# A change to a kernel

A Trainium2 kernel in raw Bass. Each change is traced through the code before it is run; then its result is given, and at the end why.

## The inputs

From the reference program:

~~~python
kernel_name = 'mk_seq_postln_d1_jaxref_r4_711e97'
~~~

The reference program's inputs, by name, type and shape:

~~~text
L0_attn_x: float32 [2, 2048, 256]
L0_attn_Wq: float32 [256, 512]
L0_attn_Wk: float32 [256, 512]
L0_attn_Wv: float32 [256, 256]
L0_attn_Wo: float32 [256, 256]
L0_attn_lambda_q1: float32 [16]
L0_attn_lambda_k1: float32 [16]
L0_attn_lambda_q2: float32 [16]
L0_attn_lambda_k2: float32 [16]
L0_attn_gamma: float32 [256]
L0_attn_beta: float32 [256]
L0_ffn_rn_g: float32 [256]
L0_ffn_rn_b: float32 [256]
L0_ffn_router_w: float32 [8, 256]
L0_ffn_router_b: float32 [8]
L0_ffn_ln_g: float32 [8, 256]
L0_ffn_ln_b: float32 [8, 256]
L0_ffn_w1: float32 [8, 256, 1024]
L0_ffn_b1: float32 [8, 1024]
L0_ffn_w2: float32 [8, 1024, 256]
L0_ffn_b2: float32 [8, 256]
~~~

## The kernel

This version passes the check below. Parts that the changes do not touch are left out, as marked.

~~~python
import math
from contextlib import ExitStack
import concourse.bass as bass
from concourse import mybir
ALU = mybir.AluOpType
ACT = mybir.ActivationFunctionType
AX = mybir.AxisListType
F32 = mybir.dt.float32
F16 = mybir.dt.float16
I32 = mybir.dt.int32
P = 128
TC = 512
TPC = TC // P
EPS = 1e-5
HD = 16
UNITS = 4
# ... lines 17 to 25 left out
def diff_attention_moe(nc, x, Wq, Wk, Wv, Wo, lq1, lk1, lq2, lk2, gamma, beta, rn_g, rn_b,
                       router_w, router_b, ln_g, ln_b, w1, b1, w2, b2, out):
    NB, S, D = x.shape
    T = NB * S
    KD = D // P
    E, _, I = w1.shape
    IC = I // P
    G = D // HD // 2
    CH = S // TC
    KB = S // P
    NT = T // P
# ... lines 37 to 42 left out
    x1d = nc.dram_tensor("x1", (T + P, D), F32, kind="Internal").ap()
    combd = nc.dram_tensor("expert_shares", (T * E, 1), F32, kind="Internal").ap()
    xhd = nc.dram_tensor("xh", (T, D), F32, kind="Internal").ap()
    xbd = nc.dram_tensor("x_shifted", (NCH, P, TPC, D), F32, kind="Internal").ap()
    TS = P
    USED = (2 * T + E * (TS - 1)) // TS
    NTL = USED + USED % 2
    with ExitStack() as top:
        ident = top.enter_context(nc.sbuf_tensor("ident", [P, P], F32))
        wo = top.enter_context(nc.sbuf_tensor("wo", [P, KD, D], F32))
# ... lines 53 to 58 left out
        lg = top.enter_context(nc.sbuf_tensor("lg", [P, NT, E], F32))
        first_heads = top.enter_context(nc.sbuf_tensor("first_heads", [P, G, 2 * P], F32))
        W2 = top.enter_context(nc.sbuf_tensor("W2", [P, E, IC, D], F32))
        with ExitStack() as held:
            values = held.enter_context(nc.sbuf_tensor("values", [P, NB * G, KB, 2 * HD], F32))
            Q = [held.enter_context(nc.sbuf_tensor(f"Q{i}", [P, CH, 2, TC], F16)) for i in range(2)]
            K = [held.enter_context(nc.sbuf_tensor(f"K{i}", [P, 2, S], F16)) for i in range(2)]
            V = [held.enter_context(nc.sbuf_tensor(f"V{i}", [P, KB, 2, 32], F32)) for i in range(2)]
# ... lines 67 to 69 left out
        W1 = top.enter_context(nc.sbuf_tensor("W1", [P, E, KD, I], F32))
        b1c = top.enter_context(nc.sbuf_tensor("b1c", [P, E, IC], F32))
        b2s = top.enter_context(nc.sbuf_tensor("b2s", [P, E, D], F32))
        owner_i = top.enter_context(nc.sbuf_tensor("owner_i", [P, NTL], I32))
        routes = top.enter_context(nc.sbuf_tensor("routes", [P, NTL, 3], I32))
        ln_cols = top.enter_context(nc.sbuf_tensor("ln_cols", [P, 2, E, KD], F32))
# ... lines 76 to 78 left out
def opener(nc, ctx):
    return (lambda n, s, d: ctx.enter_context(nc.sbuf_tensor(n, s, d)),
            lambda n, s, d: ctx.enter_context(nc.psum_tensor(n, s, d)),
            lambda n: ctx.enter_context(nc.semaphore(n)))
def stage_project(nc, a):
# ... lines 84 to 90 left out
    MC = 2 * D // P
# ... lines 92 to 94 left out
    with ExitStack() as ctx:
        sb, ps, sem = opener(nc, ctx)
# ... lines 97 to 110 left out
        pxT = [ps(f"pxT{i}", [P, TC], F32) for i in range(KD)]
        pj = [ps(f"pj{i}", [P, TC], F32) for i in range(4)]
        pv = [ps(f"pv{i}", [P, 2, D], F32) for i in range(2)]
# ... lines 114 to 250 left out
        def _(pe):
            def turn_x(n):
# ... lines 253 to 255 left out
                for k in range(KD):
                    for j in range(TPC):
                        mm = nc.tensor.transpose(pxT[k][:, j * P:(j + 1) * P], xs[:, j, k * P:(k + 1) * P], ident[:])
                mm.then_inc(x_turned, 1)
            def times_wv(n, tiles):
                for j in tiles:
                    if n >= 1 and j % 2 == 0:
                        pe.wait_ge(values_ready, TPC * (n - 1) + j + 2)
                    for k in range(KD):
                        mm = nc.tensor.matmul(pv[j // 2][:, j % 2, :], xT[n % 2][:, k, j * P:(j + 1) * P], wv[:, k, :],
                                              start=(k == 0), stop=(k == KD - 1), skip_group_check=True)
                    if j % 2 == 1:
                        mm.then_inc(v_ready, 1)
# ... lines 269 to 271 left out
            for m in range(2):
                mm = nc.tensor.transpose(pj[2][0:1, m * P:(m + 1) * P], w_peak[:, m:m + 1], ident[:])
            mm.then_inc(peaks_turned, 1)
# ... lines 275 to 283 left out
            for n in range(NC):
                pe.wait_ge(xT_ready, KD * (n + 1))
                for i in range(ITEMS):
# ... lines 287 to 290 left out
                    for k in range(KD):
                        mm = nc.tensor.matmul(pj[i % 4][:], wqk[:, k, i // MC, (i % MC) * P:(i % MC + 1) * P],
                                              xT[n % 2][:, k, :], start=(k == 0), stop=(k == KD - 1))
                    mm.then_inc(proj_ready, 1)
# ... lines 295 to 332 left out
def stage_attend(nc, a):
    qd, kd, md, od, values, Q, K, V = (a[n] for n in ("qd", "kd", "md", "od", "values", "Q", "K", "V"))
    NB, CH, G, KB, S = (a[n] for n in ("NB", "CH", "G", "KB", "S"))
# ... lines 336 to 343 left out
    RING = 4 * UNITS
    KC = S // TC
    SCALE = HD ** -0.5 * 2.0 ** (-2 * LIFT)
    with ExitStack() as ctx:
        sb, ps, sem = opener(nc, ctx)
        probs = sb("probs", [P, RING, TC], F32)
        att = [sb(f"att{i}", [P, TC], F32) for i in range(2)]
        half_max = [sb(f"half_max{i}", [P, 2, 2, TPC, KC], F32) for i in range(2)]
# ... lines 352 to 355 left out
        scores = ps("scores", [P, 2, 2, TC], F32)
        banks = [ps(f"bank{i}", [P, TC], F32) for i in range(4)]
# ... lines 358 to 375 left out
        for lc in range(RC):
# ... lines 377 to 396 left out
        def _(sp):
# ... lines 398 to 420 left out
            def pair(it):
# ... lines 422 to 427 left out
                for lc in range(RC):
# ... lines 429 to 432 left out
                    if lc == CH + 2:
                        sp.dma_start(W2[:, bass.ds(it, 1)].rearrange("p o c d -> p (o c) d"),
# ... lines 435 to 453 left out
        def _(pool):
            def copy_v(p, g):
                nc.gpsimd.tensor_copy(V[p][:, :, :, 0:HD], values[:, bass.ds(g, 1), :, :]
# ... lines 457 to 484 left out
        def _(pe):
            def score_pair(item, lc, at_pair):
# ... lines 487 to 489 left out
                for h in range(2):
                    r = slice(HALF * h, HALF * h + KR)
                    mm = nc.tensor.matmul(scores[:, b, h, :], Q[p][r, c, up, t * P:(t + 1) * P],
                                          K[p][r, up, kc * TC:(kc + 1) * TC], start=True, stop=True)
                mm.then_inc(scores_ready[b], 1)
            for i in range(AHEAD):
                for b in range(2):
                    score_pair(i, i // KB, i % KB * 2 + b)
            def scores_of(base, ls, u, attended=None):
                i = 4 * ls + u
                p, c, kb = ls % RS // (CH * KB), ls % RS // KB % CH, ls % KB
                if tile_after[i] == "attended":
                    pe.wait_ge(att_copied, attended + 1)
                elif tile_after[i] is not None:
                    pe.wait_ge(exp_done, base + tile_after[i] + 1)
                r = slice(HALF * (u % 2), HALF * (u % 2) + KM)
                nc.tensor.matmul(banks[tile_bank[i]][:], K[p][r, u // 2, kb * P:(kb + 1) * P],
                                 Q[p][r, c, u // 2, :], start=True, stop=True).then_inc(scoresT_ready, 1)
            pe.wait_ge(max_loaded[0], MXD + 1)
            for ls in range(LAG):
                for u in range(UNITS):
                    scores_of(0, ls, u)
            with pe.Fori(0, PAIRS) as it:
                for lc in range(RC):
                    for kb in range(KB):
                        j = lc * KB + kb
                        ahead = (j + AHEAD) % RS
                        item = it * RS + j + AHEAD
                        if ahead == CH * KB:
                            pe.wait_ge(qk_loaded[1], QKD * (it + 1))
                        if ahead == 0:
                            pe.wait_ge(qk_loaded[0], QKD * (it + 1))
                        if kb == KB - LAG:
                            pe.wait_ge(max_loaded[(lc + 1) % 2], MXD * (it * CH + (lc + 1) // 2 + 1) + 1)
                        def weigh(s, part):
                            wp, wk = s // KB // CH, s % KB
                            if part == 0:
                                if wk == 0:
                                    pe.wait_ge(exp_done, it * 4 * RS + att_after[s // KB] + 1)
                                else:
                                    pe.wait_ge(exp_done, it * 4 * RS + 4 * s + 4)
                                if s % (CH * KB) == 0:
                                    pe.wait_ge(v_copied, 2 * it + wp + 1)
                            for u in range(UNITS):
                                q = slice(TC // 2 * part, TC // 2 * (part + 1))
                                mm = nc.tensor.matmul(banks[att_bank[s // KB]][32 * u:32 * u + 32, q], V[wp][:, wk, u // 2, :],
                                                      probs[:, 4 * s % RING + u, q],
                                                      start=(wk == 0 and part == 0), stop=(wk == KB - 1), skip_group_check=True)
                            if part == 1:
                                mm.then_inc(pv_done, 1)
                        weigh(j, 0)
                        score_pair(item, ahead // KB, ahead % KB * 2)
                        for u in range(2):
                            scores_of(it * 4 * RS, j + LAG, u, it * RC + lc)
                        weigh(j, 1)
                        score_pair(item, ahead // KB, ahead % KB * 2 + 1)
                        for u in range(2, 4):
                            scores_of(it * 4 * RS, j + LAG, u, it * RC + lc)
        @block.scalar
        def _(act):
            def exps(base, ls):
                for u in range(UNITS):
                    i = 4 * ls + u
                    act.wait_ge(scoresT_ready, base + i + 1)
                    nc.scalar.activation(probs[:, i % RING, :], banks[tile_bank[i]][:], ACT.Exp,
                                         scale=SCALE).then_inc(exp_done, 1)
            def copy_att(it, lc):
                act.wait_ge(pv_done, it * RS + (lc + 1) * KB + 1)
                act.wait_ge(att_stored[lc % 2], 16 * (it * CH + lc // 2) + 1)
                nc.scalar.copy(att[lc % 2][:], banks[att_bank[lc]][:]).then_inc(att_copied, 1)
            for ls in range(LAG):
                exps(0, ls)
            with act.Fori(0, PAIRS) as it:
                for j in range(RS):
                    act.wait_ge(pv_done, it * RS + max(j, 1))
                    exps(it * 4 * RS, j + LAG)
                    if j % KB == KB - 1:
                        copy_att(it, j // KB)
        @block.vector
        def _(dve):
            def maxima(item, lc, i, between=None):
                for b in range(2):
                    if b == 1 and between is not None:
                        between()
                    up, t, kc = (2 * i + b) // 16, (2 * i + b) // KC % TPC, (2 * i + b) % KC
                    dve.wait_ge(scores_ready[b], item + 1)
                    nc.vector.tensor_reduce(half_max[lc % 2][:, :, up, t, kc], scores[:, b], AX.X, ALU.max
                                            ).then_inc(max_done[b], 1)
            def take_maxima(items, lc):
                dve.wait_ge(max_done[1], items + 1)
                dve.sem_inc(gate_dve, 1)
                nc.vector.tensor_reduce(row_max[:], half_max[lc % 2][:].rearrange("p h u t k -> p (h u t) k"),
                                        AX.X, ALU.max).then_inc(row_max_ready, 1)
            def turn_maxima(done, lc, loaded):
                dve.wait_ge(max_parts_ready, done)
                dve.wait_ge(max_loaded[lc % 2], loaded + 1)
                dve.sem_inc(gate_dve, 1)
                nc.vector.transpose(max_blocks[lc % 2][:], max_parts[:].rearrange("p s i -> p (s i)")
                                    ).then_inc(max_blocks_ready, 1)
            for i in range(AHEAD):
                between = None
                if i == KB:
                    between = lambda: take_maxima(KB, 0)
                if i == KB + 1:
                    between = lambda: turn_maxima(1, 0, 0)
                maxima(i, i // KB, i % KB, between)
            with dve.Fori(0, PAIRS) as it:
                for lc in range(RC):
                    for kb in range(KB):
                        ahead = (lc * KB + kb + AHEAD) % RS
                        item = it * RS + lc * KB + kb + AHEAD
                        between = None
                        if kb == CUT:
                            between = lambda: take_maxima(it * RS + (lc + 2) * KB, lc + 1)
                        if kb == CUT + 1:
                            between = lambda: turn_maxima(it * RC + lc + 2, lc + 1, MXD * (it * CH + (lc + 1) // 2))
                        maxima(item, ahead // KB, ahead % KB, between)
class Chain:
    def __init__(self, eng, sem, base=0):
        self.eng, self.sem, self.base, self.n = eng, sem, base, 0
    def add(self, ins):
        ins.then_inc(self.sem, 1)
        self.n += 1
    def wait(self):
        self.eng.wait_ge(self.sem, self.base + self.n)
def stage_join(nc, a):
    Wo, od, x1d, xhd, xbd = (a[n] for n in ("Wo", "od", "x1d", "xhd", "xbd"))
    wo, gam, lam_in, rw_rows, rg_rows, rn_rows, rb_col, lg, first_heads = (
        a[n] for n in ("wo", "gam", "lam_in", "rw_rows", "rg_rows", "rn_rows", "rb_col", "lg", "first_heads"))
    NB, NT, KD, G, D, E, ident = (a[n] for n in ("NB", "NT", "KD", "G", "D", "E", "ident"))
    NU = G * UNITS
    QUADS = NT // 4
    PAIRS = NT // 2
    CQ = QUADS // NB
    with ExitStack() as ctx:
        sb, ps, sem = opener(nc, ctx)
        lam_mul = sb("lam_mul", [P, 2, HD], F32)
        lam_sum = sb("lam_sum", [P, 2], F32)
        lam_exp = sb("lam_exp", [P, 2], F32)
        lam_neg = sb("lam_neg", [P, 1], F32)
        coef = sb("coef", [P, NU], F32)
        minus_half = sb("minus_half", [P, 4], F32)
        rn_mul = sb("rn_mul", [E, D], F32)
        rn_sum = sb("rn_sum", [E, 1], F32)
        rb_sum = sb("rb_sum", [E, 1], F32)
        rb_diag = sb("rb_diag", [E, E], F32)
        rb_ones = sb("rb_ones", [E, P], F32)
        rw_scaled = sb("rw_scaled", [E, D], F32)
        rw_T = sb("rw_T", [P, KD, E], F32)
        rbias = sb("rbias", [P, E], F32)
        heads = [sb(f"heads{i}", [P, G, TC], F32) for i in range(3)]
        xb = [sb(f"join_xb{i}", [P, TPC, D], F32) for i in range(2)]
        rcp = [sb(f"rcp{i}", [P, 2, NU], F32) for i in range(2)]
        rcc = [sb(f"rcc{i}", [P, 2, NU], F32) for i in range(2)]
        scaled = [sb(f"scaled{i}", [P, 2, NU, HD], F32) for i in range(2)]
        att = [sb(f"join_att{i}", [P, 2, D], F32) for i in range(2)]
        attT = [sb(f"join_attT{i}", [P, 2, D], F32) for i in range(2)]
        zg = [sb(f"zg{i}", [P, 2, D], F32) for i in range(2)]
        z = [sb(f"z{i}", [P, 2, D], F32) for i in range(2)]
        x1 = [sb(f"x1s{i}", [P, TPC, D], F32) for i in range(2)]
        xh = [sb(f"join_xh{i}", [P, TPC, D], F32) for i in range(2)]
        xhT = [sb(f"join_xhT{i}", [P, 2, D], F32) for i in range(2)]
        st0, st1 = ([sb(f"st{n}_{i}", [P, 2, 6], F32) for i in range(2)] for n in range(2))
        mv0, mv1 = ([sb(f"mv{n}_{i}", [P, 2, 2], F32) for i in range(2)] for n in range(2))
        ve0, rs0 = ([sb(f"{n}0_{i}", [P, 2], F32) for i in range(2)] for n in ("ve", "rs"))
        ve1, rs1, nb1 = ([sb(f"{n}1_{i}", [P, 2, 2], F32) for i in range(2)] for n in ("ve", "rs", "nb"))
        neg1 = [sb(f"neg1_{i}", [P, 2], F32) for i in range(2)]
        token_major = ps("token_major", [P, 2, NU, 32], F32)
        turn_a = ps("turn_a", [P, 2, D], F32)
        prod = ps("prod", [P, 2, D], F32)
        turn_x = ps("turn_x", [P, 2, D], F32)
        lgp = ps("lgp", [P, 2, E], F32)
# ... lines 662 to 788 left out
        def _(pe):
            def turn_heads(k):
# ... lines 791 to 795 left out
                for j in range(2):
                    t = (2 * k + j) % TPC
                    source = first_heads if k == 0 else heads[q % 3]
                    for g in range(G):
                        mm = nc.tensor.transpose(token_major[:, j, g * UNITS:(g + 1) * UNITS, :],
                                                 source[:, g, t * P:(t + 1) * P], ident[:])
                mm.then_inc(turned, 1)
            def turn_att(k):
# ... lines 804 to 806 left out
                for j in range(2):
                    for f in range(KD):
                        mm = nc.tensor.transpose(turn_a[:, j, f * P:(f + 1) * P], att[k % 2][:, j, f * P:(f + 1) * P],
                                                 ident[:])
                mm.then_inc(att_turned, 1)
            def turn_xh(k):
# ... lines 813 to 816 left out
                for j in range(2):
                    for f in range(KD):
                        mm = nc.tensor.transpose(turn_x[:, j, f * P:(f + 1) * P],
                                                 xh[q % 2][:, 2 * (k % 2) + j, f * P:(f + 1) * P], ident[:])
                mm.then_inc(xh_turned, 1)
            def times_wo(k):
# ... lines 823 to 825 left out
                for j in range(2):
                    for f in range(KD):
                        mm = nc.tensor.matmul(prod[:, j, :], attT[k % 2][:, j, f * P:(f + 1) * P], wo[:, f, :],
                                              start=(f == 0), stop=(f == KD - 1), skip_group_check=True)
                mm.then_inc(y_ready, 1)
            def times_router(k):
# ... lines 832 to 834 left out
                for j in range(2):
                    for f in range(KD):
                        mm = nc.tensor.matmul(lgp[:, j, :], xhT[k % 2][:, j, f * P:(f + 1) * P], rw_T[:, f, :],
                                              start=(f == 0), stop=(f == KD - 1), skip_group_check=True)
                mm.then_inc(logits_ready, 1)
# ... lines 840 to 958 left out
def stage_route(nc, a):
    lg, ln_g, ln_b, b1, b2, owner_i, routes, ln_cols, b1c, b2s, combd = (
        a[n] for n in ("lg", "ln_g", "ln_b", "b1", "b2", "owner_i", "routes", "ln_cols", "b1c", "b2s", "combd"))
    NT, KD, IC, E, T, TS, NTL, D, ident = (a[n] for n in ("NT", "KD", "IC", "E", "T", "TS", "NTL", "D", "ident"))
    W1, w1 = a["W1"], a["w1"]
    TM = T // TS
    with ExitStack() as ctx:
        sb, ps, sem = opener(nc, ctx)
# ... lines 967 to 1012 left out
        BR = E * IC
        rows = sb("rows", [LR + BR, P], F32)
        counted = ps("counted", [P, NT * E], F32)
        totals = ps("totals", [P, NT * E], F32)
        turned = ps("cols_turned", [P, TC], F32)
        coded = ps("coded", [P, TC], F32)
# ... lines 1019 to 1026 left out
        def _(sp):
# ... lines 1028 to 1030 left out
            for e in range(E):
                sp.dma_start(W1[:, e], w1[e].rearrange("(k p) i -> p k i", p=P)).then_inc(w1_loaded, 16)
# ... lines 1033 to 1055 left out
        def _(act):
# ... lines 1057 to 1060 left out
            nc.scalar.copy(b1c[:].rearrange("p e c -> p (e c)"), turned[:, LR:LR + BR])
        @block.tensor
        def _(pe):
# ... lines 1064 to 1071 left out
            for r in range(2):
                for t in range(NT):
                    pe.wait_ge(hot_ready, 2 * (r * NT + t + 1))
                    mm = nc.tensor.matmul(coded[:, 0:NTL], row_hot[:, r, t, :], tile_hot[:, r, t, :],
                                          start=(r == 0 and t == 0), stop=(r == 1 and t == NT - 1))
            mm.then_inc(coded_ready, 1)
        @block.vector
        def _(dve):
# ... lines 1080 to 1093 left out
            for r, src in ((0, lg), (1, lg2)):
# ... lines 1095 to 1099 left out
                if r == 0:
                    step(nc.vector.scalar_tensor_tensor(lg2[:], hot[0][:], -3.0e38, lg[:], ALU.mult, ALU.add))
            nc.vector.tensor_tensor(both[:], hot[0][:], hot[1][:], ALU.add).then_inc(both_ready, 1)
            nc.vector.tensor_tensor(gap[:], best[1][:], best[0][:], ALU.subtract).then_inc(gap_ready, 1)
            dve.wait_ge(eg_ready, 1)
            step(nc.vector.tensor_scalar(den[:], eg[:], 1.0, None, ALU.add))
            step(nc.vector.reciprocal(share[0][:], den[:]))
            step(nc.vector.tensor_tensor(share[1][:], share[0][:], eg[:], ALU.mult))
            for r in range(2):
                chain.add(nc.vector.tensor_tensor(part_of[r][:], hot[r][:], over_e(share[r][:]), ALU.mult))
            chain.wait()
            nc.vector.tensor_tensor(comb[:], part_of[0][:], part_of[1][:], ALU.add).then_inc(comb_ready, 1)
            dve.wait_ge(counted_ready, 1)
            step(nc.vector.tensor_copy(total[:].rearrange("p t e -> p (t e)"), totals[:]))
            src, d, i = total, 1, 0
            while d < NT:
                chain.add(nc.vector.tensor_copy(run[i][:, 0:d, :], src[:, 0:d, :]))
                step(nc.vector.tensor_tensor(run[i][:, d:NT, :], src[:, d:NT, :], src[:, 0:NT - d, :], ALU.add))
                src, d, i = run[i], 2 * d, 1 - i
            count = src[:, NT - 1, :].rearrange("p (e o) -> p e o", o=1).to_broadcast((P, E, TM))
            step(nc.vector.tensor_tensor(over[:], count, thr[:].rearrange("p (o m) -> p o m", o=1)
                                         .to_broadcast((P, E, TM)), ALU.is_gt))
            step(nc.vector.tensor_reduce(tiles[:], over[:], AX.X, ALU.add))
            end, d, i = tiles, 1, 0
            while d < E:
                chain.add(nc.vector.tensor_copy(ends[i][:, 0:d], end[:, 0:d]))
                step(nc.vector.tensor_tensor(ends[i][:, d:E], end[:, d:E], end[:, 0:E - d], ALU.add))
                end, d, i = ends[i], 2 * d, 1 - i
            step(nc.vector.tensor_tensor(past[:], end[:].rearrange("p (o e) -> p o e", o=1).to_broadcast((P, NTL, E)),
                                         tau[:].rearrange("p (m o) -> p m o", o=1).to_broadcast((P, NTL, E)),
                                         ALU.is_le))
            step(nc.vector.tensor_reduce(owner[:], past[:], AX.X, ALU.add))
            chain.add(nc.vector.tensor_scalar(owner_i[:], owner[:], float(E - 1), None, ALU.min))
            step(nc.vector.tensor_tensor(base[:], end[:], tiles[:], ALU.subtract))
            step(nc.vector.tensor_tensor(place[:], src[:], total[:], ALU.subtract))
            step(nc.vector.scalar_tensor_tensor(place[:], base[:].rearrange("p (o e) -> p o e", o=1)
                                                .to_broadcast((P, NT, E)), float(TS), place[:], ALU.mult, ALU.add))
            step(nc.vector.tensor_tensor(place[:], counted[:].rearrange("p (t e) -> p t e", e=E), place[:], ALU.add))
            for r in range(2):
                chain.add(nc.vector.tensor_tensor(took[r][:], hot[r][:], place[:], ALU.mult))
            chain.wait()
            for r in range(2):
                chain.add(nc.vector.tensor_reduce(slot_f[:, r], took[r][:], AX.X, ALU.add))
            chain.wait()
            step(nc.vector.tensor_copy(slot_i[:], slot_f[:]))
            chain.add(nc.vector.tensor_scalar(place_i[0][:], slot_i[:], TS - 1, None, ALU.bitwise_and))
            step(nc.vector.tensor_scalar(place_i[1][:], slot_i[:], TS.bit_length() - 1, None, ALU.logical_shift_right))
            for i in range(2):
                chain.add(nc.vector.tensor_copy(place_f[i][:], place_i[i][:]))
            chain.wait()
            for r in range(2):
                for t in range(NT):
                    nc.vector.tensor_scalar(row_hot[:, r, t, :], lane[:], place_f[0][:, r, t:t + 1], None, ALU.is_equal
                                            ).then_inc(hot_ready, 1)
                    nc.vector.tensor_scalar(tile_hot[:, r, t, :], lane[:, 0:NTL], place_f[1][:, r, t:t + 1],
                                            token[:, t:t + 1], ALU.is_equal, ALU.mult).then_inc(hot_ready, 1)
            step(nc.vector.tensor_scalar(owner[:], owner[:], float(E - 1), None, ALU.min))
            dve.wait_ge(coded_ready, 1)
            step(nc.vector.tensor_copy(code[:], coded[:, 0:NTL]))
            chain.add(nc.vector.tensor_scalar(above[:], code[:], 0.0, float(T // 2 - 1), ALU.is_gt, ALU.mult))
            chain.add(nc.vector.tensor_scalar(below[:], code[:], 0.0, float(T // 2), ALU.is_lt, ALU.mult))
            step(nc.vector.tensor_scalar(empty[:], code[:], 0.0, spare[:, 0:1], ALU.is_equal, ALU.mult))
            step(nc.vector.tensor_tensor(offset[:], above[:], below[:], ALU.add))
            step(nc.vector.tensor_tensor(goal[0][:], code[:], offset[:], ALU.add))
            chain.add(nc.vector.tensor_tensor(goal[1][:], goal[0][:], empty[:], ALU.add))
            step(nc.vector.scalar_tensor_tensor(goal[2][:], goal[0][:], float(E), owner[:], ALU.mult, ALU.add))
            for i in range(3):
                nc.vector.tensor_copy(routes[:, :, i], goal[i][:])
def stage_experts(nc, a):
    xhd, x1d, combd, W1, W2, b1c, b2s, owner_i, routes, ln_cols = (
        a[n] for n in ("xhd", "x1d", "combd", "W1", "W2", "b1c", "b2s", "owner_i", "routes", "ln_cols"))
    KD, IC, D, E, I, USED, ident = (a[n] for n in ("KD", "IC", "D", "E", "I", "USED", "ident"))
    GB = 8
    XB = 4
    FAR = XB - 1
    with ExitStack() as ctx:
        sb, ps, sem = opener(nc, ctx)
        cur = [sb(f"cur{i}", [P, XB, 3], I32) for i in range(GB // XB)]
        xg = [sb(f"xg{i}", [P, D], F32) for i in range(XB)]
        part = [sb(f"part{i}", [P, 1], F32) for i in range(XB)]
        xgT = [sb(f"xgT{i}", [P, D], F32) for i in range(2)]
        w1 = [sb(f"w1_{i}", [P, KD, I], F32) for i in range(2)]
        u = sb("u", [P, IC, P], F32)
        h = [sb(f"h{i}", [P, IC, P], F32) for i in range(2)]
        y = [sb(f"y{i}", [P, D], F32) for i in range(2)]
        ys = [sb(f"ys{i}", [P, D], F32) for i in range(2)]
        pxT = ps("e_xT", [P, TC], F32)
        pre = ps("pre", [P, IC, P], F32)
        py = [ps(f"py{i}", [P, TC], F32) for i in range(2)]
        names = ("cur_ready", "gate", "turned", "xgT_ready", "pre_ready", "u_ready", "h_ready", "py_ready", "y_ready",
                 "ys_ready", "added", "w1_ready")
        (cur_ready, gate, turned, xgT_ready, pre_ready, u_ready, h_ready, py_ready, y_ready,
         ys_ready, added, w1_ready) = (sem("e_" + n) for n in names)
        xg_loaded = [sem(f"e_xg_loaded{i}") for i in range(XB)]
        part_loaded = [sem(f"e_part_loaded{i}") for i in range(XB)]
        block = ctx.enter_context(nc.Block())
        def run(eng, step):
            for n in range(GB):
                step(n, n // XB, n, GB)
            rounds = (USED - 2 * GB) // GB
            with eng.Fori(0, rounds) as it:
                for q in range(GB):
                    step(GB * it + GB + q, GB // XB * (it + 1) + q // XB, q, GB)
            for n in range(GB * rounds + GB, USED):
                step(n, n // XB, n % GB, min(GB, USED - 1 - n))
        def owner(eng, tile):
            return eng.value_load(owner_i[0:1, bass.ds(tile, 1)], min_val=0, max_val=E - 1)
        @block.sync
        def _(sp):
            for s in (y_ready, ys_ready):
                sp.sem_inc(s, 2)
            sp.wait_ge(added, 16 * USED)
        @block.gpsimd
        def _(pool):
            def take_routes(n, i, tiles=XB):
                nc.gpsimd.tensor_copy(cur[i][:, 0:tiles, :], routes[:, bass.ds(n, tiles), :]).then_inc(cur_ready, 1)
            def gather(n, q):
                i, j = q // XB % 2, q % XB
                nc.gpsimd.indirect_dma_start(xg[j][:], None, xhd,
                                             bass.IndirectOffsetOnAxis(ap=cur[i][:, j, 0:1], axis=0)
                                             ).then_inc(xg_loaded[j], 16)
                nc.gpsimd.indirect_dma_start(part[j][:], None, combd,
                                             bass.IndirectOffsetOnAxis(ap=cur[i][:, j, 2:3], axis=0)
                                             ).then_inc(part_loaded[j], 16)
            def step(n, it, q, left):
                if left >= FAR:
                    if not isinstance(n, int) or n > 0:
                        pool.wait_ge(turned, n)
                    pool.wait_ge(ys_ready, n + 2)
                    if q % XB == XB - FAR:
                        pool.wait_ge(cur_ready, it + 2)
                    pool.sem_inc(gate, 1)
                    gather(n + FAR, (q + FAR) % GB)
                if not isinstance(n, int) or n > 0:
                    pool.wait_ge(added, 16 * n)
                pool.wait_ge(ys_ready, n + 3)
                pool.sem_inc(gate, 1)
                nc.gpsimd.indirect_dma_start(x1d, bass.IndirectOffsetOnAxis(ap=cur[q // XB][:, q % XB, 1:2], axis=0),
                                             ys[q % 2][:], None, compute_op=ALU.add).then_inc(added, 16)
                if q % XB == 0 and left >= XB:
                    take_routes(n + XB, (q // XB + 1) % 2)
            take_routes(0, 0)
            pool.wait_ge(cur_ready, 1)
            pool.sem_inc(gate, 1)
            for n in range(FAR):
                gather(n, n)
            run(pool, step)
        @block.tensor
        def _(pe):
            def turn_rows(n, it, q):
                pe.wait_ge(xg_loaded[q], 16 * (it + 1))
                for k in range(KD):
                    mm = nc.tensor.transpose(pxT[:, k * P:(k + 1) * P], xg[q][:, k * P:(k + 1) * P], ident[:])
                mm.then_inc(turned, 1)
            def times_w1(n, p):
                pe.wait_ge(w1_ready, n + 1)
                pe.wait_ge(xgT_ready, KD * (n + 1))
                for c in range(IC):
                    for k in range(KD):
                        mm = nc.tensor.matmul(pre[:, c, :], w1[p][:, k, c * P:(c + 1) * P],
                                              xgT[p][:, k * P:(k + 1) * P], start=(k == 0), stop=(k == KD - 1))
                mm.then_inc(pre_ready, 1)
            def step(n, it, q, left):
                p = q % 2
                if left >= 1:
                    pe.wait_ge(u_ready, n + 1)
                    times_w1(n + 1, 1 - p)
                if left >= 2:
                    turn_rows(n + 2, it + (q % XB + 2) // XB, (q + 2) % XB)
                e = owner(pe, n)
                pe.wait_ge(h_ready, n + 1)
                pe.wait_ge(y_ready, n + 1)
                for c in range(IC):
                    mm = nc.tensor.matmul(py[p][:, 0:D], h[p][:, c, :],
                                          W2[:, bass.ds(e, 1), c, :], start=(c == 0), stop=(c == IC - 1))
                mm.then_inc(py_ready, 1)
            turn_rows(0, 0, 0)
            times_w1(0, 0)
            turn_rows(1, 0, 1)
            run(pe, step)
        @block.scalar
        def _(act):
            def norm_rows(n, p):
                e = owner(act, n)
                act.wait_ge(turned, n + 1)
                for k in range(KD):
                    nc.scalar.activation(xgT[p][:, k * P:(k + 1) * P], pxT[:, k * P:(k + 1) * P], ACT.Identity,
                                         scale=ln_cols[:, 0, bass.ds(e, 1), k], bias=ln_cols[:, 1, bass.ds(e, 1), k]
                                         ).then_inc(xgT_ready, 1)
            def gelu(n, p):
                act.wait_ge(u_ready, n + 1)
                nc.scalar.activation(h[p][:], u[:], ACT.Gelu).then_inc(h_ready, 1)
            def weigh(n, it, q):
                act.wait_ge(part_loaded[q % XB], 16 * (it + 1))
                act.wait_ge(y_ready, n + 3)
                if not isinstance(n, int) or n > 1:
                    act.wait_ge(added, 16 * (n - 1))
                nc.scalar.activation(ys[q % 2][:], y[q % 2][:], ACT.Copy, scale=part[q % XB][:, 0:1]).then_inc(ys_ready, 1)
            def step(n, it, q, left):
                p = q % 2
                if left >= 1:
                    gelu(n + 1, 1 - p)
                if left >= 2:
                    norm_rows(n + 2, p)
                weigh(n, it, q)
            norm_rows(0, 0)
            gelu(0, 0)
            norm_rows(1, 1)
            run(act, step)
        @block.vector
        def _(dve):
            def take_w1(n, p, used):
                e = owner(dve, n)
                if used is not None:
                    dve.wait_ge(pre_ready, used)
                nc.vector.tensor_copy(w1[p][:], W1[:, bass.ds(e, 1), :, :].rearrange("p o k i -> p (o k) i")
                                      ).then_inc(w1_ready, 1)
            def add_b1(n, used):
                e = owner(dve, n)
                if used is not None:
                    dve.wait_ge(h_ready, used)
                dve.wait_ge(pre_ready, n + 1)
                nc.vector.tensor_tensor(u[:], pre[:], b1c[:, bass.ds(e, 1), :].rearrange("p o c -> p c o")
                                        .to_broadcast((P, IC, P)), ALU.add).then_inc(u_ready, 1)
            def step(n, it, q, left):
                p = q % 2
                if left >= 2:
                    take_w1(n + 2, p, n + 1)
                if left >= 1:
                    add_b1(n + 1, n + 1)
                e = owner(dve, n)
                dve.wait_ge(ys_ready, n + 1)
                dve.wait_ge(py_ready, n + 1)
                nc.vector.tensor_tensor(y[p][:], py[p][:, 0:D], b2s[:, bass.ds(e, 1), :].rearrange("p o d -> p (o d)"),
                                        ALU.add).then_inc(y_ready, 1)
            take_w1(0, 0, None)
            take_w1(1, 1, None)
            add_b1(0, None)
            run(dve, step)
def stage_finish(nc, a):
    x1d, out, NT, T, D = (a[n] for n in ("x1d", "out", "NT", "T", "D"))
    FT = TPC
    NC = NT // FT
    with ExitStack() as ctx:
        sb, ps, sem = opener(nc, ctx)
        z = sb("f_z", [P, NC, FT, D], F32)
        fin = sb("f_fin", [P, NC, FT, D], F32)
        st, mv = sb("f_st", [P, NT, 6], F32), sb("f_mv", [P, NT, 2], F32)
        ve, rs = sb("f_ve", [P, NC, FT], F32), sb("f_rs", [P, NC, FT], F32)
        minus_half = sb("f_minus_half", [P, FT], F32)
        mr, nb = sb("f_mr", [P, NC, FT], F32), sb("f_nb", [P, NC, FT], F32)
        half_set, st_ready, var_ready, ve_ready, rs_ready, mr_ready, nb_ready, fin_dve, fin_act, gate_pool, gate_dve = (
            sem("f_" + n) for n in ("half_set", "st_ready", "var_ready", "ve_ready", "rs_ready", "mr_ready", "nb_ready",
                                    "fin_dve", "fin_act", "gate_pool", "gate_dve"))
        FD = 1
        FA = FT - FD
        z_loaded = [sem(f"f_z_loaded{n}") for n in range(NC)]
        stored = sem("f_stored")
        block = ctx.enter_context(nc.Block())
        @block.sync
        def _(sp):
            for n in range(NC):
                sp.dma_start(z[:, n], x1d[0:T].rearrange("(p n j) d -> n p j d", p=P, n=NC)[n]).then_inc(z_loaded[n], 16)
            for n in range(NC):
                sp.wait_ge(fin_dve, FD * (n + 1))
                sp.wait_ge(fin_act, FA * (n + 1))
                sp.dma_start(out.rearrange("b (c j p) d -> (b c) p j d", j=FT, p=P)[n], fin[:, n]).then_inc(stored, 16)
            sp.wait_ge(stored, 16 * NC)
        @block.gpsimd
        def _(pool):
            nc.gpsimd.memset(minus_half[:], -0.5).then_inc(half_set, 1)
            pool.wait_ge(half_set, 1)
            for n in range(NC):
                pool.wait_ge(var_ready, FT * (n + 1))
                pool.sem_inc(gate_pool, 1)
                nc.gpsimd.tensor_scalar(ve[:, n], mv[:, n * FT:(n + 1) * FT, 1], EPS, None, ALU.add).then_inc(ve_ready, 1)
                pool.wait_ge(ve_ready, n + 1)
                nc.gpsimd.tensor_tensor(rs[:, n], ve[:, n], minus_half[:], ALU.pow).then_inc(rs_ready, 1)
                pool.wait_ge(rs_ready, n + 1)
                nc.gpsimd.tensor_tensor(mr[:, n], mv[:, n * FT:(n + 1) * FT, 0], rs[:, n], ALU.mult).then_inc(mr_ready, 1)
                pool.wait_ge(mr_ready, n + 1)
                nc.gpsimd.tensor_scalar(nb[:, n], mr[:, n], -1.0, None, ALU.mult).then_inc(nb_ready, 1)
        @block.scalar
        def _(act):
            for n in range(NC):
                act.wait_ge(z_loaded[n], 16)
                act.wait_ge(rs_ready, n + 1)
                act.wait_ge(nb_ready, n + 1)
                for j in range(FD, FT):
                    nc.scalar.activation(fin[:, n, j, :], z[:, n, j, :], ACT.Identity, scale=rs[:, n, j:j + 1],
                                         bias=nb[:, n, j:j + 1]).then_inc(fin_act, 1)
        @block.vector
        def _(dve):
            def moments(n):
                dve.wait_ge(z_loaded[n], 16)
                for j in range(FT):
                    nc.vector.bn_stats(st[:, n * FT + j, :], z[:, n, j, :]).then_inc(st_ready, 1)
                dve.wait_ge(st_ready, FT * (n + 1))
                dve.sem_inc(gate_dve, 1)
                for j in range(FT):
                    nc.vector.bn_aggr(mv[:, n * FT + j, :], st[:, n * FT + j, :]).then_inc(var_ready, 1)
            def normalise(n):
                dve.wait_ge(var_ready, FT * (n + 1))
                dve.wait_ge(rs_ready, n + 1)
                for j in range(FD):
                    nc.vector.tensor_scalar(fin[:, n, j, :], z[:, n, j, :], mv[:, n * FT + j, 0:1], rs[:, n, j:j + 1],
                                            ALU.subtract, ALU.mult).then_inc(fin_dve, 1)
            for n in range(NC):
                moments(n)
                if n > 0:
                    normalise(n - 1)
            normalise(NC - 1)
_INS = ["L0_attn_x", "L0_attn_Wq", "L0_attn_Wk", "L0_attn_Wv", "L0_attn_Wo", "L0_attn_lambda_q1",
        "L0_attn_lambda_k1", "L0_attn_lambda_q2", "L0_attn_lambda_k2", "L0_attn_gamma", "L0_attn_beta",
        "L0_ffn_rn_g", "L0_ffn_rn_b", "L0_ffn_router_w", "L0_ffn_router_b", "L0_ffn_ln_g", "L0_ffn_ln_b",
        "L0_ffn_w1", "L0_ffn_b1", "L0_ffn_w2", "L0_ffn_b2"]
def kernel(**inputs):
    import numpy as _np
    import concourse.bacc as _bacc
    from concourse import mybir as _mybir
    from concourse.bass_utils import run_bass_kernel_spmd as _run
# ... lines 1421 to 1431 left out
~~~

## The check

Each version is built for the chip and then run in the instruction-level simulator with its race detector on. The run must end, and the outputs must be finite and agree with the reference within bounds. A version can fail by a data race, a semaphore race, a deadlock, NaN or inf, wrong values, a read of memory that it has not written, or a refusal by the build. The simulator fills memory that was never written with NaN and refuses most reads of bytes that still belong to an earlier tile.

## Change 1, to the kernel above

~~~diff
--- before.py
+++ after.py
@@ -575,7 +575,11 @@
                     dve.wait_ge(scores_ready[b], item + 1)
                     nc.vector.tensor_reduce(half_max[lc % 2][:, :, up, t, kc], scores[:, b], AX.X, ALU.max
                                             ).then_inc(max_done[b], 1)
+            def pairs_max(lc):
+                nc.vector.tensor_tensor_reduce(probs[:, 0, :], scores[:, 0, 0], probs[:, 1, :], 1.0, -3.0e38, ALU.add, ALU.max,
+                                               half_max[lc % 2][:, 0, 0, 0, 0:1])
             def take_maxima(items, lc):
+                if lc == 0: pairs_max(lc)
                 dve.wait_ge(max_done[1], items + 1)
                 dve.sem_inc(gate_dve, 1)
                 nc.vector.tensor_reduce(row_max[:], half_max[lc % 2][:].rearrange("p h u t k -> p (h u t) k"),
~~~

### Trace

1. There is one hunk. It adds `pairs_max(lc)` to the vector block of `stage_attend`: a single `tensor_tensor_reduce` reading PSUM `scores[:, 0, 0]` and SBUF `probs[:, 1, :]`, writing `probs[:, 0, :]` and the accumulator `half_max[lc % 2][:, 0, 0, 0, 0:1]`. A call `if lc == 0: pairs_max(lc)` goes at the head of `take_maxima`, before its wait. No semaphore is added.

2. When does it run? The prologue sets `between = lambda: take_maxima(KB, 0)` at `i == KB`, so `lc` is 0 and the call is emitted. Inside the Fori, the calls pass `lc + 1`, which runs from 1 to RC on every trip. It is never 0. The instruction exists once, between `b = 0` and `b = 1` of item KB.

3. Operands: `scores` is [P, 2, 2, TC], so `scores[:, 0, 0]` is [P, 512] fp32, one 2 KiB bank. `probs[:, 0, :]` and `probs[:, 1, :]` are [P, 512] fp32. The accumulator slice is [P, 1]. One tensor input is in PSUM and one in SBUF; the Trainium skill's PSUM page allows VectorE at most one tensor input from PSUM, so that rule is kept. The two-SBUF-input quadrant hang rule does not apply. The Trainium skill does not say whether the builder takes this positional form, so a refusal remains possible but nothing printed shows one.

4. Does anything protect the PSUM bank while it is read? DVE order around the call is: wait `scores_ready[0]` for KB + 1, reduce `scores[:, 0]` with `.then_inc(max_done[b], 1)`, then `pairs_max`. The increment for b = 0 item KB belongs to the earlier reduce. PE's waits in `score_pair` are left out (lines 487 to 489). The printed signal from vector that this half of `scores` is consumed is `max_done[0]`, and it fires before the new read ends. The next PE writer is `scores[:, b, h, :]` for item KB + 1, b = 0, h = 0, the same bank and partitions. The later `max_done[1]` of item KB follows the new instruction, but it releases the other half. The new read has no increment of its own, so this looks like a PE write against a DVE read of one bank.

5. Is `half_max` ordered on the vector queue? `pairs_max` writes `half_max[0][:, 0, 0, 0, 0:1]`. Next come `dve.wait_ge(max_done[1], items + 1)` with value KB + 1, then `sem_inc(gate_dve, 1)`, then the `tensor_reduce` into `row_max` that reads all of `half_max[0]`, that element included. The call precedes the b = 1 reduce of item KB, so the wait counts only reductions issued earlier. `pairs_max` carries no `then_inc`, and this wait does not cover it. The VectorE page warns that the per-instruction DRAIN does not make a same-engine read after write safe without a semaphore. The wait and gate are sequencer operations, not an intervening DVE operation. This read after write is unordered on every schedule.

6. What of `probs`? ScalarE writes `probs[:, i % RING, :]`, slots 0 and 1 for i = 0 and 1, after `scoresT_ready`. PE issues `scores_of` only after all AHEAD prologue pairs, and AHEAD is at least KB + 2 for the prologue `turn_maxima` branch to be used. The b = 1 reduction of item KB comes after `pairs_max`, so Exp probably has not yet filled slot 1. Vector waits on no `exp_done` before the read. The input is therefore either bytes nobody wrote in this stage, holding NaN or an earlier stage's contents, or an unordered race with Exp. The printed lines do not settle who held those bytes.

7. Does the scratch output harm later work? `probs[:, 0, :]` has no completion signal either; the Exp for i = 0 writes the same slot, and `weigh(0, 0)` reads it. Any ordering would rest on increments of later vector instructions, not on one of this write's own. The altered maximum would also feed the shift of the queries, but values come second here.

8. Weighing: the `half_max` read after an unsignalled write is certain, and the `scores` bank read after its release signal adds a PSUM race. The unwritten `probs[:, 1, :]` is the strongest rival and may be met at the instruction itself; a builder refusal is a smaller chance. The forecast is a data race reported in `stage_attend`, around the first `take_maxima`.

Verdict before the run: it fails with a data race (chance of passing: 3 in 100).

### Result

The version read memory that it had not written, or went out of bounds.

~~~text
RuntimeError: Attempt to read data for sbuf tensor probs (id: 41) accessed memory that's potentially conflicting with
  - wraw (line 80, 
~~~

## Trying a fix

Step 6 found it: `probs` in the message is the input `probs[:, 1, :]`, read before any write in this stage. Line 80 is `wraw`'s allocation through `opener`, an earlier tile on those bytes. Steps 4 and 5 name the next faults: the released `scores` bank and the unsignalled `half_max` write.

~~~diff
--- before.py
+++ after.py
@@ -355,4 +355,5 @@
         max_blocks = [sb(f"max_blocks{i}", [P, 32], F16) for i in range(2)]
         scores = ps("scores", [P, 2, 2, TC], F32)
+        pairs_max_done = sem("pairs_max_done")
         banks = [ps(f"bank{i}", [P, TC], F32) for i in range(4)]
         names = ("row_max_ready", "high_ready", "max_parts_ready", "max_blocks_ready", "max_rows_written",
@@ -577,8 +578,11 @@
                                             ).then_inc(max_done[b], 1)
             def pairs_max(lc):
+                nc.vector.memset(probs[:, 1, :], 0.0).then_inc(pairs_max_done, 1)
+                dve.wait_ge(scores_ready[0], 1)
+                dve.wait_ge(pairs_max_done, 1)
                 nc.vector.tensor_tensor_reduce(probs[:, 0, :], scores[:, 0, 0], probs[:, 1, :], 1.0, -3.0e38, ALU.add, ALU.max,
-                                               half_max[lc % 2][:, 0, 0, 0, 0:1])
+                                               half_max[lc % 2][:, 0, 0, 0, 0:1]).then_inc(pairs_max_done, 1)
+                dve.wait_ge(pairs_max_done, 2)
             def take_maxima(items, lc):
-                if lc == 0: pairs_max(lc)
                 dve.wait_ge(max_done[1], items + 1)
                 dve.sem_inc(gate_dve, 1)
@@ -591,4 +595,5 @@
                 nc.vector.transpose(max_blocks[lc % 2][:], max_parts[:].rearrange("p s i -> p (s i)")
                                     ).then_inc(max_blocks_ready, 1)
+            pairs_max(0)
             for i in range(AHEAD):
                 between = None
~~~

The memset supplies zeros and its wait orders the read. Run before item 0's maxima, the reduction holds the bank until `max_done[0]` and targets the slot that item owns, which the ordinary reduce then rewrites. Exp likely follows through `max_loaded[0]`, though that chain crosses left-out lines. One more semaphore is needed but no SBUF space. The remaining risks are a hidden semaphore rule and the detector's view of the accumulator write; both look modest. Chance of passing: 83 in 100.

The patched version passed the check.

The pass confirms that the refused read goes once slot 1 is written first, and the patch cures the fault. It was not run on a chip. The zeros, the earlier call, the wait for `scores_ready[0]` and the two added completion waits were tested only together. `wraw` being an earlier stage's tile, and Exp following through `max_loaded[0]`, rest on left-out lines. Given up: the place in `take_maxima` and any effect on the maxima, since the ordinary reduction rewrites that element.

## Why change 1 failed

The rule is the check's own: most reads of bytes that still belong to an earlier tile are refused. Before the change no printed vector line touched `probs`. Its printed readers are PE's `weigh` matmuls, which wait on `exp_done` and so come after the slots are filled.

On a chip the instruction would read leftover bytes and put a value derived from them in `half_max`, which feeds `row_max`. Whether the output suffers was not run, and the lines using the maxima are left out.

The trace in hindsight. Step 8 went wrong. Step 6 had the cause: "The input is therefore either bytes nobody wrote in this stage, holding NaN or an earlier stage's contents, or an unordered race with Exp." Step 8 demoted it to a rival and ranked the `half_max` hazard first as "certain".

That hazard needs `pairs_max` to have executed, since the conflicting `tensor_reduce` into `row_max` is issued after it. The operand read belongs to `pairs_max` itself, so a refusal there is met earlier. The evidence for that order was in the printed lines: PE issues `scores_of` only after all its prologue pairs, and Exp waits on `scoresT_ready`, so the printed order favoured unwritten bytes over a race.

The missing wait in step 5 and the late bank read in step 4 remain sound suspicions that no run reported. The patched version is built to remove both: the call now precedes item 0's maxima, and vector waits for its completion before going on. That `scores[:, 0]` is still held there rests on PE's waits in `score_pair`, which are left out.

To carry over. When an added instruction borrows a buffer as an input, find that slot's first writer in the stage before weighing missing waits. If the buffer is allocated in that stage and the writer comes later in the engines' chain, the operand read itself likely fails this check ahead of any race of a later instruction with the instruction's results.
